# A change to a kernel

A Trainium2 kernel in raw Bass. Each change is traced through the code before it is run; then its result is given, and at the end why.

## The inputs

The reference program's inputs, by name, type and shape:

~~~text
x: float32 [1, 1024, 128]
ctx_1024: float32 [1, 6404, 128]
mask_BxSxS2_bk1: bool [1, 1024, 6404]
L0_xattn_Wq: float32 [128, 128]
L0_xattn_bq: float32 [128]
L0_xattn_Wk: float32 [128, 128]
L0_xattn_bk: float32 [128]
L0_xattn_Wv: float32 [128, 128]
L0_xattn_bv: float32 [128]
L0_xattn_Wo: float32 [128, 128]
L0_xattn_bo: float32 [128]
L0_ffn_gate_w: float32 [8, 128]
L0_ffn_w1: float32 [512, 8, 128]
L0_ffn_b1: float32 [8, 512]
L0_ffn_w2: float32 [128, 8, 512]
L0_ffn_b2: float32 [8, 128]
~~~

## The kernel

This version passes the check below. Parts that the changes do not touch are left out, as marked.

~~~python
import concourse.bass as bass
from concourse import mybir
from contextlib import ExitStack
F32 = mybir.dt.float32
BF16 = mybir.dt.bfloat16
U8 = mybir.dt.uint8
U16 = mybir.dt.uint16
I32 = mybir.dt.int32
U32 = mybir.dt.uint32
ACT = mybir.ActivationFunctionType
ALU = mybir.AluOpType
AX = mybir.AxisListType
P = 128
S, D, H = 1024, 128, 16
HD = D // H
S2 = 6404
E, F = 8, 512
QT = S // P
FT = F // P
T = -(-S2 // P)
PAD = T * P - S2
KW = T * P
SCALE = float(HD) ** -0.5
# ... lines 24 to 29 stand in the diff
ROW = D + 2
XS_CUTS = [(0, 2), (2, 8), (8, 16), (16, NT)]
WST = 1032
COMBOS = [(0, 0), (1, 0), (2, 0), (0, 1), (1, 1), (0, 2), (1, 2)]
Q_RUNS = [(0, 3, 0), (3, 2, 1), (5, 2, 2)]
KEY_RUNS = [(8, 3), (32, 2), (48, 2)]
KEY_DMAS = 2 * len(KEY_RUNS)
G = H // 2
# ... lines 38 to 42 left out
CTX_CUTS = [(1, 12), (12, 24), (24, 36), (36, T)]
def build(nc, x, ctx_in, mask, Wq, bq, Wk, bk, Wv, bv, Wo, bo, gate_w, w1, b1, w2, b2, out):
    with ExitStack() as es:
        def sb(name, shape, dt):
            return es.enter_context(nc.sbuf_tensor(name, shape, dt))
        def sem(name):
            return es.enter_context(nc.semaphore(name))
# ... lines 50 to 53 left out
        mask_u8 = sb("mask_u8", [P, QT, KW], U8)
# ... lines 55 to 57 left out
        arenaB = sb("arenaB", [P, 4, 1024], F32)
        qS = sb("qS", [P, G, S], BF16)
        arenaC = sb("arenaC", [P, 1664], F32)
        wT = sb("wT", [P, 4, D], F32)
# ... lines 62 to 66 left out
        w1T = sb("w1T", [P, E, FT, P], F32)
        w2T = sb("w2T", [P, E, FT, D], F32)
        brow = sb("brow", [1, 4, D], F32)
        ones = sb("ones", [P, 512], F32)
        ident = sb("ident", [P, P], F32)
        identb = sb("identb", [P, P], BF16)
        nbig = sb("nbig", [P, P], BF16)
        maskT = sb("maskT", [P, 2, S], BF16)
        stat = sb("stat", [P, 5, QT], F32)
        keys = sb("keys", [P, G, P], BF16)
        keys_in = sb("keys_in", [P, G, P], BF16)
# ... lines 78 to 80 left out
        headsel = sb("headsel", [P, H], BF16)
        wq_turned = sb("wq_turned", [P, D], F32)
        bq_turned = sb("bq_turned", [1, D], F32)
        qk_col = sb("qk_col", [P, 2], F32)
        bv_all = sb("bv_all", [P, D], F32)
        norms = sb("norms", [H, 4], F32)
# ... lines 87 to 97 stand in the diff
        mparts = peak[:, 384:576].bitcast(BF16).rearrange("p (c k) -> p c k", c=3)
        mpT = peak[:, 576:768].bitcast(BF16).rearrange("p (c k) -> p c k", c=3)
        xn = arenaA[:, 0:1024].rearrange("p (t d) -> p t d", d=D)
# ... lines 101 to 113 left out
        vsumB = arenaC[:, 1473:1601]
        g1 = arenaC[:, 1601:1649].rearrange("p (a t) -> p a t", a=6)
        vsrow = arenaC[0:1, 1344:1472]
        csT = arenaC[:, 1472:1473]
        cbuf = arenaC[:, 1024:1152]
        kparts = arenaC[:, 1152:1344].bitcast(BF16).rearrange("p (c k) -> p c k", c=3)
        kres = arenaC[:, 640:768].rearrange("p (a k) -> p a k", a=1)
        s2row = arenaC[0:1, 768:896]
        vnext = arenaC[:, 896:1024]
        mbf = arenaC[:, 0:512].bitcast(BF16).rearrange("p (t k) -> p t k", t=QT)
# ... lines 124 to 127 left out
        after = ctx_sb[:, :, :].rearrange("p t d -> p (t d)")
        x2 = after[:, 0:1024].rearrange("p (t d) -> p t d", d=D)
        rows = [arenaA[:, ROW * QT * k:ROW * QT * (k + 1)].rearrange("p (t c) -> p t c", c=ROW) for k in range(2)]
# ... lines 131 to 136 left out
        g = after[:, 5120:5888].rearrange("p (a b) -> p a b", a=12)
        epi_e = after[0:E, 3072:4096]
        nmax = early[:, 2688:2720].rearrange("p (a h) -> p a h", a=2)
# ... lines 140 to 145 stand in the diff
        tail = arenaB[:, :, :].rearrange("p a b -> p (a b)")
        before_b = tail[:, 0:64].bitcast(BF16)
        ones_b = tail[:, 64:128].bitcast(BF16)
# ... lines 149 to 153 left out
        fill = w1T[:, :, :, :].rearrange("p e a d -> p (e a d)")[:, 0:3 * ROW].rearrange("p (b c) -> p b c", b=3)
# ... lines 155 to 168 left out
        bank = es.enter_context(nc.psum_tensor("bank", [P, 8, 512], F32))
        maskT_ps = bank[:, 7, :].bitcast(BF16)
        b6 = bank[:, 6, :]
        b7 = bank[:, 7, :]
        sizes = bank[:, 4:6, :].rearrange("p a (t h) -> p (a t) h", h=H)
        names = ("x_in w_in row_in gate_in b1_in b2_in w1_in w2_in ctx_in ctxpad pad const ln sqrt xnT_ps xT_sb "
                 "q_ps q_sb qw qr qzero wt_ps wt_sb wtb_ps wtb_sb and_ cs_ps cs_sb pl_ps pl_sb plan_ready m_cb "
# ... lines 176 to 186 stand in the diff
        @block.sync
        def _(sp):
            sp.dma_start(x_sb[:, :, :], x.rearrange("a (p t) d -> p (a t) d", t=QT)).then_inc(s["x_in"], 16)
            for i, w in enumerate((Wq, Wk, Wv, Wo)):
                sp.dma_start(wraw[:, i, :], w).then_inc(s["w_in"], 16)
# ... lines 192 to 205 stand in the diff
                             qparts[:, part:part + 1, :].broadcast_to([P, reps, S])).then_inc(s["qw"], 16)
            sp.wait_ge(s["qw"], 16 * len(Q_RUNS))
            for half in range(2):
# ... lines 209 to 218 stand in the diff
                for w in range(2):
                    for row, parts in KEY_RUNS:
                        sp.dma_start(keys_in[64 * w + row:64 * w + row + HD * parts, :, :],
                                     kparts_dram.rearrange("c (d g w) k -> w (c d) g k", d=HD, w=2)[w, 0:HD * parts]).then_inc(read, 16)
# ... lines 223 to 234 stand in the diff
                for w in range(2):
                    for c in range(3):
# ... lines 237 to 243 stand in the diff
            sp.dma_start(w2raw, w2).then_inc(s["w2_in"], 16)
            sp.wait_ge(s["fill"], 2)
            for b in range(3):
                sp.dma_start(xs_dram.rearrange("(j s) c -> s j c", s=P)[:, b:NT:3, :],
                             fill[:, b:b + 1, :].broadcast_to([P, len(range(b, NT, 3)), ROW])).then_inc(s["xs_fill"], 16)
            sp.wait_ge(s["scat"], 16 * 2 * QT)
            for k, (j0, j1) in enumerate(XS_CUTS):
# ... lines 251 to 259 left out
        def _(pool):
# ... lines 261 to 265 left out
            nc.gpsimd.affine_select(out=ident[:, :], in_=ident[:, :], compare_op=ALU.not_equal, fill=1.0,
                                    base=0, pattern=[[-1, P]], channel_multiplier=1).then_inc(s["const"], 1)
# ... lines 268 to 273 left out
            nc.gpsimd.affine_select(out=nbig[:, :], in_=nbig[:, :], compare_op=ALU.not_equal, fill=-BIG,
                                    base=0, pattern=[[-1, P]], channel_multiplier=1).then_inc(s["const"], 1)
            nc.gpsimd.affine_select(out=tri[:, :], in_=tri[:, :], compare_op=ALU.is_gt, fill=0.0,
                                    base=0, pattern=[[1, 64]], channel_multiplier=-1).then_inc(s["const"], 1)
            nc.gpsimd.iota(iota_s[:, :], [[1, 64]], base=0, channel_multiplier=0,
                           allow_small_or_imprecise_dtypes=True).then_inc(s["const"], 1)
            nc.gpsimd.iota(iota_p[:, :], [[0, 1]], base=0, channel_multiplier=1,
                           allow_small_or_imprecise_dtypes=True).then_inc(s["const"], 1)
            nc.gpsimd.iota(iota_e[:, :], [[0, QT], [1, E]], base=0, channel_multiplier=0,
                           allow_small_or_imprecise_dtypes=True).then_inc(s["const"], 1)
            nc.gpsimd.memset(mask_u8[:, :, 0:PAD], 1).then_inc(s["pad"], 1)
# ... lines 285 to 290 stand in the diff
                pool.dma_start(qS[64 * w:64 * w + 8, :, :].bitcast(F32),
                               ones_rows.rearrange("p (a q) -> p a q", a=1).broadcast_to([8, G, 512])).then_inc(s["qzero"], 16)
            for w in range(2):
                nc.gpsimd.memset(keys_in[64 * w:64 * w + 8, :, :].bitcast(F32), 0.0).then_inc(s["kzero"], 1)
                pool.wait_ge(s["kzero"], w + 1)
            nc.gpsimd.memset(vcur[:, :, :], 0.0).then_inc(s["vzero"], 1)
            pool.wait_ge(s["vzero"], 1)
            nc.gpsimd.memset(vcur[:, :, HD:HD + 1], 1.0).then_inc(s["vinit"], 1)
            for k in range(len(CTX_CUTS)):
# ... lines 300 to 302 left out
            first = pool.value_load(plan[0:1, 0:1], min_val=0, max_val=T - 1)
            nc.gpsimd.tensor_copy(cbuf[:, :], ctx_sb[:, bass.ds(first, 1), :].rearrange("p a d -> p (a d)")).then_inc(s["cb"], 1)
# ... lines 305 to 310 stand in the diff
                tile = pool.value_load(place, min_val=0, max_val=T - 1)
                pool.wait_ge(ct, i + 1)
                nc.gpsimd.tensor_copy(cbuf[:, :], ctx_sb[:, bass.ds(tile, 1), :].rearrange("p a d -> p (a d)")).then_inc(cb, 1)
                return tile
            def mask_tile(i, tile):
                pool.wait_ge(s["m_qk"], i * 16 + 17)
                nc.gpsimd.tensor_copy(mbf[:, :, :], mask_u8[:, :, bass.ds(tile * P, P)]).then_inc(s["m_mb"], 1)
# ... lines 318 to 323 stand in the diff
                pool.wait_ge(s["m_ct"], n + 2)
                pool.sem_inc(s["pool_at"], 1)
                pool.wait_ge(s["m_mb"], n)
                pool.sem_inc(s["pool_at"], 1)
            nc.gpsimd.memset(fill[:, :, :], 0.0).then_inc(s["fill"], 1)
            pool.wait_ge(s["fill"], 1)
            nc.gpsimd.iota(fill[:, :, ROW - 1].bitcast(I32), [[P, 3]], base=PAIRS, channel_multiplier=1).then_inc(s["fill"], 1)
# ... lines 331 to 337 left out
            nc.gpsimd.affine_select(out=before_b[:, :], in_=before_b[:, :], compare_op=ALU.is_gt, fill=0.0,
                                    base=0, pattern=[[1, P]], channel_multiplier=-1).then_inc(s["tconst"], 1)
            nc.gpsimd.affine_select(out=below[:, :, :], in_=below[:, :, :], compare_op=ALU.is_gt, fill=0.0,
                                    base=0, pattern=[[1, E], [-1, E]], channel_multiplier=0).then_inc(s["tconst"], 1)
            nc.gpsimd.iota(steps_j[:, :, :], [[0, E], [P, QT]], base=0, channel_multiplier=0,
                           allow_small_or_imprecise_dtypes=True).then_inc(s["tconst"], 1)
            pool.wait_ge(s["ac"], n * 8 + 2)
            pool.sem_inc(s["pool_at"], 1)
            nc.gpsimd.iota(tile_idx[:, :, :], [[1, 24], [0, E]], base=0, channel_multiplier=0,
                           allow_small_or_imprecise_dtypes=True).then_inc(s["tconst"], 1)
# ... lines 348 to 350 left out
            nc.gpsimd.tensor_copy(rows[1][:, :, 0:D], xn2).then_inc(s["rows"], 1)
# ... lines 352 to 363 left out
        def layer_norm(dve, xin, xout, scratch, done, sqrt_done):
# ... lines 365 to 369 left out
            mean, var, root, inv, t1 = (stat[:, k, :] for k in range(5))
# ... lines 371 to 392 left out
        def _(dve):
            dve.wait_ge(s["x_in"], 16)
            layer_norm(dve, x_sb[:, :, :], xn, sq, s["ln"], s["sqrt"])
            dve.wait_ge(s["const"], 11)
            nc.vector.tensor_reduce(headsel[:, :], identb[:, :].rearrange("p (d h) -> p h d", d=HD), axis=AX.X, op=ALU.max).then_inc(s["hs"], 1)
            qp = bank[:, 2:4, :].rearrange("p a b -> p (a b)")
            at = {"and": 0, "or": 0}
            def ors(b, t0, t1):
# ... lines 401 to 407 stand in the diff
                                                   ALU.logical_shift_left, ALU.bitwise_or).then_inc(s["and_"], 1)
                    at["and"] += 1
            def folds(b):
                c0, c1 = MASK_CUTS[b]
                w = P // 4
                av = and_acc[:, :].rearrange("p (t w) -> p t w", w=w)[:, c0:c1]
                ov = or_acc.rearrange("p (t w) -> p t w", w=w)[:, c0:c1]
                dve.wait_ge(s["and_"], at["and"])
                nc.vector.tensor_tensor(ov[:, :, 0:w // 2], av[:, :, 0:w // 2], av[:, :, w // 2:w], ALU.bitwise_or).then_inc(s["or_"], 1)
                at["or"] += 1
                dve.wait_ge(s["or_"], at["or"])
                nc.vector.tensor_tensor(av[:, :, 0:w // 2], av[:, :, 0:w // 2], av[:, :, w // 2:w], ALU.bitwise_and).then_inc(s["and_"], 1)
                at["and"] += 1
                w //= 2
                while w > 1:
                    w //= 2
                    dve.wait_ge(s["and_"], at["and"])
                    nc.vector.tensor_tensor(av[:, :, 0:w], av[:, :, 0:w], av[:, :, w:2 * w], ALU.bitwise_and).then_inc(s["and_"], 1)
                    dve.wait_ge(s["or_"], at["or"])
                    nc.vector.tensor_tensor(ov[:, :, 0:w], ov[:, :, 0:w], ov[:, :, w:2 * w], ALU.bitwise_or).then_inc(s["or_"], 1)
                    at["and"] += 1
                    at["or"] += 1
                dve.wait_ge(s["and_"], at["and"])
                dve.wait_ge(s["or_"], at["or"])
                ab = and_acc[:, :].bitcast(U8).rearrange("p (t b) -> p t b", b=P)[:, c0:c1, 0:4]
                ob = or_acc.bitcast(U8).rearrange("p (t b) -> p t b", b=P)[:, c0:c1, 0:4]
                nc.vector.tensor_reduce(cnt4[:, 0, c0:c1], ab, axis=AX.X, op=ALU.add)
                last = nc.vector.tensor_reduce(cnt4[:, 1, c0:c1], ob, axis=AX.X, op=ALU.add)
# ... lines 436 to 455 stand in the diff
            dve.wait_ge(s["pl_sb"], 2)
            nc.vector.tensor_tensor(tcol[0:T, 2:3], tcol[0:T, 0:1], tcol[0:T, 1:2], ALU.subtract).then_inc(s["pl_sb"], 1)
            nc.vector.tensor_reduce(csT[:, :], csums, axis=AX.X, op=ALU.add).then_inc(s["cs_sb"], 1)
            dve.wait_ge(s["bd_ps"], 1)
            nc.vector.tensor_reduce(norms[:, 0:2], bank[0:H, 2, 0:2 * P].rearrange("p (a k) -> p a k", a=2), axis=AX.X, op=ALU.max).then_inc(s["bd"], 1)
            dve.wait_ge(s["bd"], 3)
            nc.vector.tensor_tensor(norms[:, 2:3], norms[:, 0:1], norms[:, 1:2], ALU.mult).then_inc(s["bd"], 1)
# ... lines 463 to 469 left out
            nc.vector.tensor_reduce(bound[:, 0:1], bank[0:1, 4, 0:H], axis=AX.X, op=ALU.max).then_inc(s["bd"], 1)
            dve.wait_ge(s["pl_ps"], 3)
            nc.vector.tensor_copy(plan[0:1, 0:64], b6[0:1, 64:128])
            nc.vector.tensor_scalar(bound[:, 4:5], b6[0:1, 128:129], 0.5, None, ALU.is_lt).then_inc(s["pl_sb"], 1)
            dve.wait_ge(s["pl_sb"], 7)
            nc.vector.tensor_tensor(plan[0:1, 66:67], b6[0:1, 129:130], bound[:, 4:5], ALU.add)
            nc.vector.tensor_scalar(plan[0:1, 64:65], b6[0:1, 128:129], 1.0, None, ALU.max).then_inc(s["pl_sb"], 1)
            dve.wait_ge(s["bd_sqrt"], 1)
            nc.vector.tensor_scalar(bound[:, 2:3], bound[:, 1:2], BOUND / SCALE, None, ALU.is_le).then_inc(s["bd"], 1)
            dve.wait_ge(s["bd"], 6)
# ... lines 480 to 488 stand in the diff
                nc.vector.tensor_copy(cT[:, :], b7[:, 0:P]).then_inc(ctsb, 1)
            def key_parts(i, kv, kch):
                dve.wait_ge(kv, i + 1)
                kt = b7[:, P:2 * P]
                nc.vector.tensor_scalar(kparts[:, 0, :], kt, qk_col[:, 1:2], None, ALU.add).then_inc(kch, 1)
                dve.wait_ge(kch, i * 4 + 1)
                nc.vector.scalar_tensor_tensor(kres[:, 0, :], kt, qk_col[:, 1:2], kparts[:, 0, :], ALU.add, ALU.subtract).then_inc(kch, 1)
                dve.wait_ge(kch, i * 4 + 2)
                nc.vector.tensor_copy(kparts[:, 1, :], kres[:, 0, :]).then_inc(kch, 1)
                dve.wait_ge(kch, i * 4 + 3)
                nc.vector.tensor_tensor(kparts[:, 2, :], kres[:, 0, :], kparts[:, 1, :], ALU.subtract).then_inc(kch, 1)
            def key_copy(i, read, copied):
                dve.wait_ge(read, i * 16 * KEY_DMAS + 16 * KEY_DMAS)
                nc.vector.tensor_copy(keys[:, :, :].bitcast(F32), keys_in[:, :, :].bitcast(F32)).then_inc(copied, 1)
            def parts(i):
                key_parts(i, s["kv"], s["kch"])
# ... lines 505 to 521 stand in the diff
                def key_parts_max(i):
# ... lines 523 to 529 stand in the diff
                        t, hh = u // 2, u % 2
                        dve.wait_ge(s["m_qk"], i * 16 + u + 18)
# ... lines 532 to 540 left out
                    key_copy(i + 1, s["m_kr"], s["m_kc"])
                dve.wait_ge(s["m_max"], n + 1)
                m2 = rmax[:, :, :, :].rearrange("p w g t -> p (w g t)")
                nc.vector.tensor_scalar(mres[:, 0, :], m2, -BIG / 4, -1.0, ALU.max, ALU.mult).then_inc(s["m_fin"], 1)
                dve.wait_ge(s["m_fin"], 1)
                parts3(dve, [mparts[:, k, :] for k in range(3)], mres[:, 0, :], [mres[:, 1, :]], s["m_fin"], 1)
                dve.wait_ge(s["m_finT"], 1)
# ... lines 548 to 555 stand in the diff
                dve.wait_ge(s["m_mb"], n)
                dve.sem_inc(s["dve_at"], 1)
            def mask_in_bf16(i):
                tile = dve.value_load(plan[0:1, bass.ds(i, 1)], min_val=0, max_val=T - 1)
                dve.wait_ge(s["mt"], i + 1)
                nc.vector.tensor_copy(mbf[:, :, :], mask_u8[:, :, bass.ds(tile * P, P)]).then_inc(s["mb"], 1)
            def mask_copy(i):
                dve.wait_ge(s["mt"], i + 2)
                nc.vector.tensor_copy(maskT[:, bass.ds(i % 2, 1), :], maskT_ps.rearrange("p (a q) -> p a q", a=1)).then_inc(s["mc"], 1)
            def value_copy():
                nc.vector.tensor_copy(vcur[:, :, 0:HD], vnext[:, :].rearrange("p (h d) -> p h d", d=HD)).then_inc(s["vc"], 1)
            def add(i, k):
                dve.wait_ge(s["pv"], i * 8 + k + 5)
                dve.wait_ge(s["ac"], i * 8 + k + 2)
# ... lines 570 to 593 stand in the diff
                        add(i, k - 1)
                    if k == 4 and masks:
                        mask_copy(i + 1)
                add(i, 7)
                dve.wait_ge(s["vn"], i + 2)
                value_copy()
            partial = dve.value_load(plan[0:1, 66:67], min_val=0, max_val=T)
# ... lines 601 to 608 left out
            for hf in range(2):
                dve.wait_ge(s["u_ps"], hf + 1)
                U = bank[:, 4 * hf:4 * hf + 4, :].rearrange("p t (k c) -> p (t k) c", c=32)
                c0 = 5 * hf
# ... lines 613 to 684 left out
            nc.vector.tensor_tensor(tiles_upto[0:1, :], tiles_below[0:1, :], n_tiles[0:1, :], ALU.add).then_inc(s["tile_tab"], 1)
            dve.wait_ge(s["tile_tab"], 1)
            nc.vector.tensor_tensor(tile_cmp, tiles_upto[0:1, :].rearrange("p (a e) -> p a e", a=1).broadcast_to([1, 24, E]), tile_idx, ALU.is_le).then_inc(s["tile_tab"], 1)
            dve.wait_ge(s["tile_tab"], 2)
            nc.vector.tensor_reduce(tile_e, tile_cmp, axis=AX.X, op=ALU.add).then_inc(s["tile_tab"], 1)
            dve.wait_ge(s["tile_tab"], 3)
            nc.vector.tensor_scalar(tile_e_i, tile_e, float(E - 1), None, ALU.min).then_inc(s["tile_tab"], 1)
# ... lines 692 to 696 left out
            dve.wait_ge(s["tile_tab"], 4)
# ... lines 698 to 702 left out
                nc.vector.tensor_copy(xsT[:, j % 2, :], bank[:, j % 2, 0:P]).then_inc(s["T_sb"], 1)
# ... lines 704 to 709 left out
                nc.vector.tensor_copy(wst[:, j % 3, 512:1024], w2T[:, bass.ds(e, 1), :, :].rearrange("p x a d -> p (x a d)")).then_inc(s["stg"], 1)
# ... lines 711 to 728 left out
                nc.vector.tensor_tensor(x2, x2, back[k].rearrange("p (t d) -> p t d", d=D), ALU.add).then_inc(s["fin"], 1)
        @block.scalar
        def _(act):
            act.wait_ge(s["row_in"], 64)
            for row, flat in ((0, bq_turned), (1, bk_turned)):
                nc.scalar.activation(flat[:, :].rearrange("p (d h) -> p h d", h=H), brow[0:1, row, :].rearrange("p (h d) -> p h d", d=HD), ACT.Copy).then_inc(s["qk_rows"], 1)
            act.wait_ge(s["wt_ps"], 1)
            nc.scalar.activation(wT[:, :, :], bank[:, 4, :].rearrange("p (a b) -> p a b", a=4), ACT.Copy).then_inc(s["wt_sb"], 1)
# ... lines 737 to 749 stand in the diff
                    for k in range(2):
                        act.wait_ge(s["xnT_ps"], k + 1)
                        nc.scalar.activation(xT[:, 512 * k:512 * k + 512], bank[:, 2 + k, :], ACT.Copy).then_inc(s["xT_sb"], 1)
# ... lines 753 to 759 stand in the diff
                        nc.scalar.activation(q_squares[:, k, :], bank[:, 2 + k, :], ACT.Square, bias=qk_col[:, 0:1]).then_inc(s["qsqr"], 1)
                if c < CHUNKS:
                    w = min(512, KW - 512 * c)
                    act.wait_ge(s["cc_ps"], c + 1)
                    nc.scalar.activation(ctx_cT[:, c % 2, 0:w], bank[:, c % 2, 0:w], ACT.Copy, accum_out=csums[:, c:c + 1]).then_inc(s["cc_sb"], 1)
                if c >= 1:
                    w = min(512, KW - 512 * (c - 1))
                    act.wait_ge(s["kk_ps"], c)
                    if c >= 3:
                        act.wait_ge(s["kn_ps"], c - 2)
                    nc.scalar.activation(squares[:, (c - 1) % 2, 0:w], bank[:, 6 + (c - 1) % 2, 0:w], ACT.Square, bias=qk_col[:, 1:2]).then_inc(s["sqr"], 1)
            act.wait_ge(s["bd"], 5)
# ... lines 772 to 781 stand in the diff
                    act.wait_ge(s["qk"], i * 16 + u + 18)
                    act.wait_ge(s["pv"], i * 8 + u // 2 + 1)
                    nc.scalar.activation(probs[u % 8], bank[:, 2 * BUFS[u]:2 * BUFS[u] + 2, :].rearrange("p a b -> p (a b)"),
                                         ACT.Exp, scale=SCALE).then_inc(s["ex"], 1)
            act.wait_ge(s["ln2"], 6)
            nc.scalar.activation(stat[:, 2, :], stat[:, 1, :], ACT.Sqrt).then_inc(s["sqrt2"], 1)
# ... lines 788 to 803 left out
        def _(pe):
            mm = nc.tensor.matmul
# ... lines 806 to 832 left out
            def query_norms():
                pe.wait_ge(s["hs"], 1)
                pe.wait_ge(s["qsqr"], 2)
                for k in range(2):
                    for t in range(4):
                        last = mm(sizes[:, T + 4 * k + t, :], q_squares[:, k, t * P:(t + 1) * P], headsel[:, :], start=True, stop=True)
                last.then_inc(s["qn_ps"], 1)
# ... lines 840 to 853 stand in the diff
                    if c >= 2:
                        pe.wait_ge(s["cc_sb"], c - 1)
# ... lines 856 to 859 left out
                    last.then_inc(s["cc_ps"], 1)
                if 1 <= c <= CHUNKS:
                    w = min(512, KW - 512 * (c - 1))
                    pe.wait_ge(s["cc_sb"], c)
                    if c >= 3:
                        pe.wait_ge(s["sqr"], c - 2)
                    mm(bank[:, 6 + (c - 1) % 2, 0:w], wk_turned[:, :], ctx_cT[:, (c - 1) % 2, 0:w], start=True, stop=True).then_inc(s["kk_ps"], 1)
# ... lines 867 to 876 stand in the diff
            pe.wait_ge(s["bd"], 2)
            nc.tensor.transpose(bank[0:H, 2, 0:P], nmax[:, 0, :], ident[:, :])
            nc.tensor.transpose(bank[0:H, 2, P:2 * P], nmax[:, 1, :], ident[:, :]).then_inc(s["bd_ps"], 1)
            pe.wait_ge(s["pl_sb"], 3)
            mm(b6[0:T, 3:4], tri[0:T, 0:T], tcol[0:T, 2:3], start=True, stop=True)
            mm(b6[0:T, 4:5], tri[0:T, 0:T], tcol[0:T, 1:2], start=True, stop=False)
            mm(b6[0:T, 4:5], ones[0:T, 0:T], tcol[0:T, 2:3], start=False, stop=True).then_inc(s["pl_ps"], 1)
            pe.wait_ge(s["bd"], 4)
            mm(bank[0:1, 4, 0:H], norms[:, 2:3], ident[0:H, 0:H], start=True, stop=True).then_inc(s["bd_ps"], 1)
            pe.wait_ge(s["pl_sb"], 6)
# ... lines 887 to 894 stand in the diff
            n = pe.value_load(plan[0:1, 64:65], min_val=1, max_val=T)
            def turn(i, cb, ct):
                pe.wait_ge(cb, i + 1)
                nc.tensor.transpose(b7[:, 0:P], cbuf[:, :], ident[:, :]).then_inc(ct, 1)
            def project(i, ctsb, kv, values):
                pe.wait_ge(ctsb, i + 1)
                last = mm(b7[:, P:2 * P], wk_turned[:, :], cT[:, :], start=True, stop=True)
                if values:
                    last = mm(b7[:, 2 * P:3 * P], cT[:, :], wT[:, 2, :], start=True, stop=True)
                last.then_inc(kv, 1)
# ... lines 905 to 920 stand in the diff
                pe.sem_inc(s["m_ct"], 1)
                pe.sem_inc(s["m_qk"], 16)
                pe.sem_inc(s["m_qk"], 1)
                turn(0, s["m_cb"], s["m_ct"])
                project(0, s["m_ctsb"], s["m_kv"], False)
                with pe.Fori(0, n) as i:
                    pe.wait_ge(s["m_kc"], i + 2)
                    pe.wait_ge(s["m_mb"], i + 1)
                    for u in range(16):
                        t, hh = u // 2, u % 2
                        pe.wait_ge(s["m_red"], i * 16 + u + 1)
                        for a in range(2):
                            o = bank[:, 2 * hh + a, :]
                            mm(o, nbig[:, :], mbf[:, t, :].rearrange("p (a k) -> p a k", a=1).broadcast_to([P, 4, P]), start=True, stop=False)
                            for b in range(4):
                                pair, rows = 4 * hh + b, slice(64 * a, 64 * a + 64)
# ... lines 937 to 944 left out
                for c in range(3):
                    last = nc.tensor.transpose(pt[:, c * P:(c + 1) * P], mparts[:, c, :], identb[:, :])
                last.then_inc(s["m_finT"], 1)
                pe.wait_ge(s["m_kch"], n * 4 + 4)
                pe.wait_ge(s["shift"], 96)
                pe.wait_ge(s["kones"], 1)
                pe.sem_inc(s["pe_at"], 1)
# ... lines 952 to 958 stand in the diff
                g, cols = 2 * (kk // 2) + u % 2, slice(512 * (kk % 2), 512 * (kk % 2) + 512)
                if hides:
                    for a in range(2):
                        mm(bank[:, b + a, :], nbig[:, :], maskT[:, bass.ds(tile % 2, 1), cols].rearrange("p a q -> p (a q)"), start=True, stop=False)
                for a in range(2):
                    rows = slice(64 * a, 64 * a + 64)
                    last = mm(bank[:, b + a, :], keys[rows, g, :], qS[rows, g, cols], start=not hides, stop=True, tile_position=(64 * a, 0))
                last.then_inc(s["qk"], 1)
            def values(i, k):
                pe.wait_ge(s["ex"], i * 16 + 2 * k + 5)
# ... lines 969 to 974 stand in the diff
                              probs[(2 * k + j // 2) % 8][:, q:q + 512], start=True, stop=True, tile_position=(0, 32 * j))
                last.then_inc(s["pv"], 1)
            def mask_turn(i):
                pe.wait_ge(s["mb"], i + 1)
# ... lines 979 to 991 stand in the diff
            def tile_steps(i, hides):
                project(i + 1, s["ctsb"], s["kv"], True)
# ... lines 994 to 1083 left out
            first = {j0: k for k, (j0, _) in enumerate(XS_CUTS)}
# ... lines 1085 to 1089 left out
                nc.tensor.transpose(bank[:, j % 2, 0:P], xs_sb[:, j, 0:D], ident[:, :]).then_inc(s["T_ps"], 1)
# ... lines 1091 to 1132 left out
~~~

## The check

Each version is built for the chip and then run in the instruction-level simulator with its race detector on. The run must end, and the outputs must be finite and agree with the reference within bounds. A version can fail by a data race, a semaphore race, a deadlock, NaN or inf, wrong values, a read of memory that it has not written, or a refusal by the build. The simulator fills memory that was never written with NaN and refuses most reads of bytes that still belong to an earlier tile.

## Change 1, to the kernel above

~~~diff
--- before.py
+++ after.py
@@ -24,6 +24,7 @@
 BIG = 2.0 ** 100
 EPS = 1e-5
 MASK_CUTS = [(0, 30), (30, T)]
+ROW_CUTS = [[(0, 2), (2, 4), (4, 6), (6, QT)], [(0, 4), (4, 6), (6, 7), (7, QT)]]
 GATE_STEPS = 18
 PAIRS = 2 * S
 NT = (PAIRS - E) // P + E
@@ -87,11 +88,14 @@
         bound = sb("bound", [1, 5], F32)
         tri = sb("tri", [64, 64], F32)
         iota_s = sb("iota_s", [64, 64], F32)
-        iota_p = sb("iota_p", [64, 1], F32)
+        iota_p = sb("iota_p", [P, 1], F32)
+        shift_rows = sb("shift_rows", [P, 1], F32)
+        shift_col = sb("shift_col", [P, 1], F32)
         hot = sb("hot", [64, 64], F32)
         plan = sb("plan", [1, 72], I32)
         iota_e = sb("iota_e", [P, QT * E], F32)
-        peak = maskT[:, :, :].rearrange("p a q -> p (a q)").bitcast(F32)
+        w1flat = w1T[:, :, :, :].rearrange("p e a d -> p (e a d)")
+        peak = w1flat[:, 512:1536]
         tmax = peak[:, 0:128].rearrange("p (w g t) -> p w g t", g=G, t=QT)
         rmax = peak[:, 768:896].rearrange("p (w g t) -> p w g t", g=G, t=QT)
         mres = peak[:, 128:384].rearrange("p (a k) -> p a k", a=2)
@@ -140,6 +144,8 @@
         csums = early[:, 2720:2720 + CHUNKS]
         q_squares = arenaA[:, 3584:4096].bitcast(BF16).rearrange("p (b k) -> p b k", b=2)
         ones_rows = arenaB[0:8, 0, 0:512]
+        rowkey = arenaB[:, 1:4, :].rearrange("p a b -> p (a b)")
+        pick = w1flat[:, 1632:3168].bitcast(BF16)
         squares = early[:, 2176:2688].bitcast(BF16).rearrange("p (b k) -> p b k", b=2)
         xs_sb = masks_f32[:, 0:NT * ROW].rearrange("p (j c) -> p j c", c=ROW)
         hT = masks_f32[:, 3000:4024].rearrange("p (b t q) -> p b t q", b=2, t=FT)
@@ -176,11 +182,11 @@
                  "m_ct m_ctsb m_kv m_kch m_kw m_kr m_mb m_qk m_red m_max m_fin m_finT m_finsb shift cb ct ctsb kv "
                  "kch kw kr vc mb mt mc vn or_ qk ex pv ac u_ps u_dve cq_ps cq_sb at_ps x2s ln2 sqrt2 x2T_ps "
                  "x2T_sb lg gt gtexp gT_ps gT_sb hps hact yps yacc b2ps outs vinit sp_at pool_at dve_at pe_at hs "
-                 "qn_ps kn_ps bd bd_ps bd_sqrt bd_row kones sqr cc_ps cc_sb kk_ps wk_sb xs_fill fill rows scat T_ps T_sb stg rank_ps slot tile_tab acc0 acc1 fin tconst s2 bias kzero vzero kb_ps kb_sb qk_rows qk_ps qk_sb ones_in qsqr "
+                 "qn_ps kn_ps bd bd_ps bd_sqrt bd_row kones sqr cc_ps cc_sb kk_ps wk_sb xs_fill fill rows scat T_ps T_sb stg rank_ps slot tile_tab acc0 acc1 fin tconst s2 bias kzero vzero kb_ps kb_sb qk_rows qk_ps qk_sb ones_in qsqr rowkey pick scol k0_ps "
                  "kc m_kc").split()
         s = {n: sem(n) for n in names}
         ctx_in_s = [sem(f"ctx_in{k}") for k in range(len(CTX_CUTS))]
-        mask_in = [[None] + [sem(f"mask_in{b}_{t}") for t in range(1, QT)] for b in range(len(MASK_CUTS))]
+        mask_in = [[sem(f"mask_in{b}_{j}") for j in range(len(ROW_CUTS[b]))] for b in range(len(MASK_CUTS))]
         xs_in = [sem(f"xs_in{k}") for k in range(len(XS_CUTS))]
         y_out = [sem(f"y_out{k}") for k in range(3)]
         block = es.enter_context(nc.Block())
@@ -192,14 +198,25 @@
             for i, b in enumerate((bq, bk, bv, bo)):
                 sp.dma_start(brow[0:1, i, :], b.rearrange("(a n) -> a n", a=1)).then_inc(s["row_in"], 16)
             c = ctx_in[0, P - PAD:S2, :].rearrange("(t p) d -> p t d", p=P)
-            for k, (t0, t1) in enumerate(CTX_CUTS):
+            m = mask.rearrange("a (p t) k -> p (a t) k", t=QT)
+            def context(k):
+                t0, t1 = CTX_CUTS[k]
                 sp.dma_start(ctx_sb[:, t0:t1, :], c[:, t0 - 1:t1 - 1, :]).then_inc(ctx_in_s[k], 16)
-            m = mask.rearrange("a (p t) k -> p (a t) k", t=QT)
-            for b, (c0, c1) in enumerate(MASK_CUTS):
+            def mask_rows(b, j):
+                c0, c1 = MASK_CUTS[b]
                 k0 = max(c0 * P, PAD)
-                sp.dma_start(mask_u8[:, 0:2, k0:c1 * P], m[:, 0:2, k0 - PAD:c1 * P - PAD]).then_inc(mask_in[b][1], 16)
-                for t in range(2, QT):
-                    sp.dma_start(mask_u8[:, t, k0:c1 * P], m[:, t, k0 - PAD:c1 * P - PAD]).then_inc(mask_in[b][t], 16)
+                t0, t1 = ROW_CUTS[b][j]
+                sp.dma_start(mask_u8[:, t0:t1, k0:c1 * P], m[:, t0:t1, k0 - PAD:c1 * P - PAD]).then_inc(mask_in[b][j], 16)
+            context(0)
+            context(1)
+            mask_rows(0, 0)
+            mask_rows(0, 1)
+            context(2)
+            context(3)
+            mask_rows(0, 2)
+            mask_rows(0, 3)
+            for j in range(len(ROW_CUTS[1])):
+                mask_rows(1, j)
             sp.wait_ge(s["q_sb"], 4)
             for c, reps, part in Q_RUNS:
                 sp.dma_start(qparts_dram[c:c + reps].rearrange("c p q -> p c q"),
@@ -209,10 +226,10 @@
                 for w in range(2):
                     sp.dma_start(qS[64 * w + 8:64 * w + 64, 4 * half:4 * half + 4, :],
                                  qparts_dram.rearrange("c (d g w) q -> w (c d) g q", d=HD, w=2)[w, :, 4 * half:4 * half + 4]).then_inc(s["qr"], 16)
-            def key_rows(i, chain, written, read, copied):
+            def key_rows(i, first, chain, written, read, copied):
                 sp.wait_ge(chain, i * 4 + 4)
                 sp.dma_start(kparts_dram.rearrange("c p k -> p c k"), kparts[:, :, :]).then_inc(written, 16)
-                sp.wait_ge(written, i * 16 + 16)
+                sp.wait_ge(written, i * 16 + 16 - 16 * first)
                 sp.sem_inc(s["sp_at"], 1)
                 sp.wait_ge(copied, i + 1)
                 sp.sem_inc(s["sp_at"], 1)
@@ -223,12 +240,10 @@
             sp.wait_ge(s["plan_ready"], 1)
             n = sp.value_load(plan[0:1, 64:65], min_val=1, max_val=T)
             partial = sp.value_load(plan[0:1, 66:67], min_val=0, max_val=T)
-            key_rows(0, s["kch"], s["kw"], s["kr"], s["kc"])
             general = sp.value_load(plan[0:1, 65:66], min_val=0, max_val=1)
             with sp.If(general):
-                sp.wait_ge(s["kr"], 16 * KEY_DMAS)
                 with sp.Fori(0, n + 1) as i:
-                    key_rows(i, s["m_kch"], s["m_kw"], s["m_kr"], s["m_kc"])
+                    key_rows(i, 0, s["m_kch"], s["m_kw"], s["m_kr"], s["m_kc"])
                 sp.wait_ge(s["m_kr"], n * 16 * KEY_DMAS + 16 * KEY_DMAS)
                 sp.sem_inc(s["sp_at"], 1)
                 sp.wait_ge(s["m_finsb"], 1)
@@ -237,7 +252,7 @@
                         sp.dma_start(qS[64 * w + c:64 * w + c + 1, :, :].rearrange("a g (t q) -> a (g t) q", q=P),
                                      mpT[64 * w:64 * w + 64, c, :]).then_inc(s["shift"], 16)
             with sp.Fori(1, n + 1) as i:
-                key_rows(i, s["kch"], s["kw"], s["kr"], s["kc"])
+                key_rows(i, 1, s["kch"], s["kw"], s["kr"], s["kc"])
             sp.wait_ge(s["mb"], partial + 1)
             sp.sem_inc(s["sp_at"], 1)
             sp.dma_start(w1raw, w1.rearrange("(a p) e d -> p a e d", p=P)).then_inc(s["w1_in"], 16)
@@ -285,6 +300,16 @@
             nc.gpsimd.memset(ctx_sb[:, 0, :], 0.0).then_inc(s["ctxpad"], 1)
             pool.wait_ge(s["ctxpad"], 1)
             pool.dma_start(ctx_sb[PAD:P, 0, :], ctx_in[0, 0:P - PAD, :]).then_inc(s["ctx_in"], 16)
+            nc.gpsimd.memset(rowkey, -1.0).then_inc(s["rowkey"], 1)
+            pool.wait_ge(s["rowkey"], 1)
+            sources = rowkey.rearrange("p (c g w r) -> p c g w r", c=3, g=G, w=2)
+            for j, (part, _) in enumerate(COMBOS):
+                nc.gpsimd.iota(sources[:, part, :, :, 8 + HD * j:8 + HD * (j + 1)], [[2, G], [1, 2], [H, HD]], base=0, channel_multiplier=0,
+                               allow_small_or_imprecise_dtypes=True).then_inc(s["rowkey"], 1)
+            nc.gpsimd.memset(shift_rows[:, :], 0.0).then_inc(s["rowkey"], 1)
+            pool.wait_ge(s["rowkey"], len(COMBOS) + 2)
+            for w in range(2):
+                nc.gpsimd.memset(shift_rows[64 * w:64 * w + 1, :], 1.0).then_inc(s["rowkey"], 1)
             nc.gpsimd.memset(ones_rows, BF16_ONES).then_inc(s["ones_in"], 1)
             pool.wait_ge(s["ones_in"], 1)
             for w in range(2):
@@ -305,6 +330,7 @@
             nc.gpsimd.memset(s2row[:, :], float(S2)).then_inc(s["s2"], 1)
             pool.wait_ge(s["qw"], 16 * len(Q_RUNS))
             pool.wait_ge(s["qn_ps"], 1)
+            pool.wait_ge(s["kch"], 4)
             nc.gpsimd.memset(arenaA[:, :], 0.0).then_inc(s["ac"], 1)
             n = pool.value_load(plan[0:1, 64:65], min_val=1, max_val=T)
             def tile_in(i, place, cb, ct):
@@ -318,6 +344,7 @@
             general = pool.value_load(plan[0:1, 65:66], min_val=0, max_val=1)
             with pool.If(general):
                 pool.wait_ge(s["ct"], 2)
+                pool.wait_ge(s["mt"], 2)
                 with pool.Fori(0, n) as i:
                     mask_tile(i, tile_in(i, plan[0:1, bass.ds(i, 1)], s["m_cb"], s["m_ct"]))
                 tile_in(n, plan[0:1, 0:1], s["m_cb"], s["m_ct"])
@@ -401,7 +428,9 @@
                 c0, c1 = MASK_CUTS[b]
                 words = slice(c0 * P // 4, c1 * P // 4)
                 for t in range(t0, t1):
-                    dve.wait_ge(mask_in[b][t], 16)
+                    for j, (r0, _) in enumerate(ROW_CUTS[b]):
+                        if r0 in ((0, 1) if t == 1 else (t,)):
+                            dve.wait_ge(mask_in[b][j], 16)
                     if t > 1:
                         dve.wait_ge(s["and_"], at["and"])
                     nc.vector.scalar_tensor_tensor(and_acc[:, words], maskw[:, 0, words] if t == 1 else and_acc[:, words], 1, maskw[:, t, words],
@@ -436,20 +465,24 @@
                 if b == len(MASK_CUTS) - 1:
                     last.then_inc(s["pl_sb"], 1)
             dve.wait_ge(s["pad"], 1)
-            ors(0, 1, 3)
+            ors(0, 1, 4)
+            dve.wait_ge(s["rowkey"], len(COMBOS) + 4)
+            nc.vector.tensor_scalar(pick, rowkey, iota_p[:, :], None, ALU.is_equal).then_inc(s["pick"], 1)
+            ors(0, 4, QT)
+            folds(0)
             dve.wait_ge(s["qk_sb"], 1)
             dve.wait_ge(s["q_sb"], 1)
             nc.vector.scalar_tensor_tensor(qres, qp, qk_col[:, 0:1], qparts[:, 0, :], ALU.add, ALU.subtract).then_inc(s["q_sb"], 1)
-            ors(0, 3, 5)
+            ors(1, 1, 4)
             dve.wait_ge(s["q_sb"], 3)
             nc.vector.tensor_tensor(qparts[:, 2, :], qres, qparts[:, 1, :], ALU.subtract).then_inc(s["q_sb"], 1)
-            ors(0, 5, QT)
-            folds(0)
-            ors(1, 1, QT)
-            folds(1)
+            ors(1, 4, QT)
             dve.wait_ge(s["kn_ps"], CHUNKS)
             nc.vector.tensor_reduce(nmax[:, 0, :], sizes[:, T:T + QT, :].rearrange("p t h -> p h t"), axis=AX.X, op=ALU.max).then_inc(s["bd"], 1)
             nc.vector.tensor_reduce(nmax[:, 1, :], sizes[:, 0:T, :].rearrange("p t h -> p h t"), axis=AX.X, op=ALU.max).then_inc(s["bd"], 1)
+            folds(1)
+            dve.wait_ge(s["kb_ps"], 1)
+            nc.vector.tensor_copy(bv_all[:, :], bank[:, 3, P:2 * P]).then_inc(s["kb_sb"], 1)
             dve.wait_ge(s["pl_ps"], 1)
             nc.vector.tensor_scalar(tcol[0:T, 0:1], b6[0:T, 0:1], 255.0 * 4 * P - 0.5, None, ALU.is_lt)
             nc.vector.tensor_scalar(tcol[0:T, 1:2], b6[0:T, 1:2], 0.5, None, ALU.is_lt).then_inc(s["pl_sb"], 1)
@@ -480,9 +513,9 @@
             nc.vector.tensor_scalar(plan[0:1, 65:66], bound[:, 2:3], -1.0, 1.0, ALU.mult, ALU.add).then_inc(s["bd"], 1)
             nc.vector.scalar_tensor_tensor(bound[:, 3:4], bound[:, 1:2], -1.0, bound[:, 2:3], ALU.mult, ALU.mult).then_inc(s["plan_ready"], 1)
             dve.wait_ge(s["plan_ready"], 1)
-            dve.wait_ge(s["kb_ps"], 1)
-            nc.vector.tensor_copy(bv_all[:, :], bank[:, 3, P:2 * P]).then_inc(s["kb_sb"], 1)
             dve.wait_ge(s["kb_sb"], 1)
+            tile0 = dve.value_load(plan[0:1, 0:1], min_val=0, max_val=T - 1)
+            nc.vector.tensor_copy(mbf[:, :, :], mask_u8[:, :, bass.ds(tile0 * P, P)]).then_inc(s["mb"], 1)
             n = dve.value_load(plan[0:1, 64:65], min_val=1, max_val=T)
             def turned(i, ct, ctsb):
                 dve.wait_ge(ct, i + 2)
@@ -505,17 +538,16 @@
                 nc.vector.tensor_tensor(vnext[:, :], b7[:, 2 * P:3 * P], bv_all[:, :], ALU.add).then_inc(s["vn"], 1)
             dve.sem_inc(s["kc"], 1)
             turned(0, s["ct"], s["ctsb"])
+            dve.wait_ge(s["bd_row"], 1)
+            dve.wait_ge(s["rowkey"], len(COMBOS) + 4)
+            nc.vector.tensor_tensor(shift_col[:, :], bank[:, 4, 64:65], shift_rows[:, :], ALU.mult).then_inc(s["scol"], 1)
             parts(0)
-            dve.wait_ge(s["bd_row"], 1)
-            dve.wait_ge(s["kzero"], 2)
-            nc.vector.tensor_copy(keys_in[0:1, :, :].rearrange("p g k -> p (g k)"), bank[0:1, 4, 64:65].broadcast_to([1, G * P])).then_inc(s["bias"], 1)
+            dve.wait_ge(s["mt"], 2)
+            nc.vector.tensor_copy(maskT[:, 0, :], bank[:, 2, :].bitcast(BF16)).then_inc(s["mc"], 1)
             dve.wait_ge(s["cs_ps"], 1)
-            nc.vector.tensor_copy(vsrow[:, :], bank[0:1, 3, 256:384]).then_inc(s["cs_sb"], 1)
-            dve.wait_ge(s["cs_ps"], 2)
-            nc.vector.tensor_copy(vsumB[:, :], bank[:, 3, 384:512]).then_inc(s["cs_sb"], 1)
+            nc.vector.tensor_copy(vsrow[:, :], b6[0:1, 256:384]).then_inc(s["cs_sb"], 1)
             general = dve.value_load(plan[0:1, 65:66], min_val=0, max_val=1)
             with dve.If(general):
-                dve.wait_ge(s["kw"], 16)
                 nc.vector.memset(rmax[:, :, :, :], -4.0 * BIG).then_inc(s["m_max"], 1)
                 dve.sem_inc(s["m_kc"], 1)
                 dve.sem_inc(s["m_red"], 2)
@@ -523,7 +555,7 @@
                     turned(i, s["m_ct"], s["m_ctsb"])
                     key_parts(i, s["m_kv"], s["m_kch"])
                 key_parts_max(0)
-                dve.wait_ge(s["bias"], 2)
+                dve.wait_ge(s["scol"], 1)
                 key_copy(0, s["m_kr"], s["m_kc"])
                 with dve.Fori(0, n) as i:
                     for u in range(16):
@@ -548,8 +580,10 @@
                 nc.vector.tensor_copy(mpT[:, :, :], bank[:, 0, 0:192].bitcast(BF16).rearrange("p (c q) -> p c q", c=3)).then_inc(s["m_finsb"], 1)
                 dve.wait_ge(s["m_kc"], n + 2)
                 dve.wait_ge(s["shift"], 96)
-                nc.vector.memset(keys_in[0:3, :, :], 1.0)
-                nc.vector.memset(keys_in[64:67, :, :], 1.0).then_inc(s["kones"], 1)
+                for w in range(2):
+                    nc.vector.memset(keys_in[64 * w:64 * w + 3, :, :], 1.0)
+                    last = nc.vector.memset(shift_col[64 * w:64 * w + 3, :], 1.0)
+                last.then_inc(s["kones"], 1)
                 dve.wait_ge(s["kones"], 1)
                 dve.wait_ge(s["m_kw"], n * 16 + 16)
                 dve.sem_inc(s["dve_at"], 1)
@@ -570,24 +604,22 @@
                 a = accU[:, k // 2, 512 * (k % 2):512 * (k % 2) + 512]
                 nc.vector.tensor_tensor(a, bank[:, 6, :], a, ALU.add).then_inc(s["ac"], 1)
             dve.sem_inc(s["ac"], 1)
-            mask_in_bf16(0)
             dve.wait_ge(s["vinit"], 1)
             dve.wait_ge(s["vn"], 1)
             value_copy()
-            mask_copy(0)
-            dve.wait_ge(s["bias"], 2)
-            key_copy(0, s["kr"], s["kc"])
+            dve.wait_ge(s["cs_ps"], 2)
+            nc.vector.tensor_copy(vsumB[:, :], b6[:, 384:512]).then_inc(s["cs_sb"], 1)
             turned(1, s["ct"], s["ctsb"])
+            dve.wait_ge(s["k0_ps"], 1)
             def tile_sums(i, masks):
                 for k in range(8):
                     if k == 0:
-                        dve.wait_ge(s["kw"], i * 16 + 16)
                         parts(i + 1)
                     if k == 1 and masks:
                         mask_in_bf16(i + 1)
                     if k == 6:
                         dve.wait_ge(s["qk"], i * 16 + 33)
-                        key_copy(i + 1, s["kr"], s["kc"])
+                        key_copy(i, s["kr"], s["kc"])
                     if k == 7:
                         turned(i + 2, s["ct"], s["ctsb"])
                     if k >= 1:
@@ -737,13 +769,13 @@
             act.wait_ge(s["wt_sb"], 1)
             for which, turn in ((1, wk_turned), (0, wq_turned)):
                 nc.scalar.activation(turn[:, :].rearrange("p (d h) -> p h d", h=H), wT[:, which, :].rearrange("p (h d) -> p h d", d=HD), ACT.Copy).then_inc(s["wk_sb"], 1)
-            act.wait_ge(s["ln"], 6)
-            nc.scalar.activation(stat[:, 2, :], stat[:, 1, :], ACT.Sqrt).then_inc(s["sqrt"], 1)
             act.wait_ge(s["wt_ps"], 2)
             nc.scalar.activation(gateT[:, :], bank[:, 5, 0:E], ACT.Copy).then_inc(s["wt_sb"], 1)
             nc.scalar.activation(b1T[:, :, :].rearrange("p e a -> p a e"), bank[:, 5, 64:64 + FT * E].rearrange("p (a e) -> p a e", a=FT), ACT.Copy).then_inc(s["wt_sb"], 1)
             act.wait_ge(s["qk_ps"], 1)
             nc.scalar.activation(qk_col[:, :], bank[:, 5, 128:130], ACT.Copy).then_inc(s["qk_sb"], 1)
+            act.wait_ge(s["ln"], 6)
+            nc.scalar.activation(stat[:, 2, :], stat[:, 1, :], ACT.Sqrt).then_inc(s["sqrt"], 1)
             act.wait_ge(s["qk_sb"], 1)
             for c in range(CHUNKS + 1):
                 if c == 3:
@@ -753,7 +785,7 @@
                 if c == 6:
                     act.wait_ge(s["q_ps"], 1)
                     nc.scalar.activation(qparts[:, 0, :], bank[:, 2:4, :].rearrange("p a b -> p (a b)"), ACT.Identity, bias=qk_col[:, 0:1]).then_inc(s["q_sb"], 1)
-                if c == 7:
+                if c == 11:
                     act.wait_ge(s["q_sb"], 2)
                     nc.scalar.activation(qparts[:, 1, :], qres, ACT.Copy).then_inc(s["q_sb"], 1)
                     for k in range(2):
@@ -772,10 +804,14 @@
             nc.scalar.activation(bound[:, 1:2], bound[:, 0:1], ACT.Sqrt, scale=1.02).then_inc(s["bd_sqrt"], 1)
             act.wait_ge(s["plan_ready"], 1)
             n = act.value_load(plan[0:1, 64:65], min_val=1, max_val=T)
+            nc.scalar.preload_act_table(ACT.Exp)
             act.wait_ge(s["bd_row"], 1)
             act.wait_ge(s["kzero"], 2)
-            nc.scalar.activation(keys_in[64:65, :, :].rearrange("p g k -> p (g k)"), bank[64:65, 4, 64:65].broadcast_to([1, G * P]), ACT.Copy).then_inc(s["bias"], 1)
-            nc.scalar.preload_act_table(ACT.Exp)
+            for w in range(2):
+                nc.scalar.activation(keys_in[64 * w:64 * w + 1, :, :].rearrange("p g k -> p (g k)"), bank[64 * w:64 * w + 1, 4, 64:65].broadcast_to([1, G * P]), ACT.Copy).then_inc(s["bias"], 1)
+            act.wait_ge(s["scol"], 1)
+            act.wait_ge(s["k0_ps"], 1)
+            nc.scalar.activation(keys[:, :, :].rearrange("p g k -> p (g k)"), bank[:, 0:2, :].rearrange("p a b -> p (a b)"), ACT.Identity, bias=shift_col[:, :]).then_inc(s["kc"], 1)
             act.sem_inc(s["ex"], 3)
             with act.Fori(0, n) as i:
                 for u in range(16):
@@ -840,14 +876,13 @@
             pe.wait_ge(s["ctx_in"], 16)
             pe.wait_ge(s["qk_sb"], 1)
             pe.wait_ge(s["wk_sb"], 2)
-            pe.wait_ge(s["hs"], 1)
             cuts = {t0: k for k, (t0, _) in enumerate(CTX_CUTS)}
             for c in range(CHUNKS + 2):
                 if c == 3:
                     normed_turn()
                 if c == 5:
                     queries()
-                if c == 8:
+                if c == 12:
                     query_norms()
                 if c < CHUNKS:
                     tiles = range(4 * c, min(4 * c + 4, T))
@@ -867,10 +902,14 @@
                 if c >= 2:
                     w = min(512, KW - 512 * (c - 2))
                     pe.wait_ge(s["sqr"], c - 1)
+                    if c == 2:
+                        pe.wait_ge(s["hs"], 1)
                     for t in range(w // P):
                         last = mm(sizes[:, 4 * (c - 2) + t, :], squares[:, (c - 2) % 2, t * P:(t + 1) * P], headsel[:, :], start=True, stop=True)
                     last.then_inc(s["kn_ps"], 1)
             pe.wait_ge(s["sqr"], CHUNKS)
+            pe.wait_ge(s["q_sb"], 2)
+            mm(bank[:, 3, P:2 * P], ones[0:1, 0:P], brow[0:1, 2, :], start=True, stop=True).then_inc(s["kb_ps"], 1)
             pe.wait_ge(s["pl_sb"], 1)
             mm(b6[0:T, 0:1], cnt4[:, 0, :], ones[:, 0:1], start=True, stop=True)
             mm(b6[0:T, 1:2], cnt4[:, 1, :], ones[:, 0:1], start=True, stop=True).then_inc(s["pl_ps"], 1)
@@ -887,8 +926,6 @@
             mm(b6[0:1, 64:128], iota_p[0:T, :], hot[0:T, :], start=True, stop=True)
             mm(b6[0:1, 128:129], tcol[0:T, 0:1], ones[0:T, 0:1], start=True, stop=True)
             mm(b6[0:1, 129:130], tcol[0:T, 2:3], ones[0:T, 0:1], start=True, stop=True).then_inc(s["pl_ps"], 1)
-            pe.wait_ge(s["q_sb"], 2)
-            mm(bank[:, 3, P:2 * P], ones[0:1, 0:P], brow[0:1, 2, :], start=True, stop=True).then_inc(s["kb_ps"], 1)
             pe.wait_ge(s["plan_ready"], 1)
             mm(bank[:, 4, 64:65], ones[0:1, 0:P], bound[0:1, 3:4], start=True, stop=True).then_inc(s["bd_row"], 1)
             pe.wait_ge(s["pl_sb"], 8)
@@ -905,16 +942,16 @@
             pe.sem_inc(s["ct"], 1)
             turn(0, s["cb"], s["ct"])
             project(0, s["ctsb"], s["kv"], True)
-            pe.wait_ge(s["kb_sb"], 1)
             pe.wait_ge(s["cs_sb"], 1)
-            mm(bank[0:1, 3, 256:384], csT[:, :], wT[:, 2, :], start=True, stop=True).then_inc(s["cs_ps"], 1)
-            pe.wait_ge(s["cs_sb"], 2)
-            pe.wait_ge(s["s2"], 1)
-            mm(bank[:, 3, 384:512], ones[0:1, 0:P], vsrow[0:1, :], start=True, stop=False)
-            mm(bank[:, 3, 384:512], s2row[0:1, :], brow[0:1, 2, :], start=False, stop=True).then_inc(s["cs_ps"], 1)
+            mm(b6[0:1, 256:384], csT[:, :], wT[:, 2, :], start=True, stop=True).then_inc(s["cs_ps"], 1)
+            pe.sem_inc(s["mt"], 1)
+            pe.wait_ge(s["mb"], 1)
+            for t in range(QT):
+                last = nc.tensor.transpose(bank[:, 2, :].bitcast(BF16)[:, t * P:(t + 1) * P], mbf[:, t, :], identb[:, :])
+            last.then_inc(s["mt"], 1)
             general = pe.value_load(plan[0:1, 65:66], min_val=0, max_val=1)
             with pe.If(general):
-                pe.wait_ge(s["cs_sb"], 3)
+                pe.wait_ge(s["mc"], 1)
                 pe.wait_ge(s["vn"], 1)
                 pe.wait_ge(s["qr"], 64)
                 pe.wait_ge(s["qzero"], 32)
@@ -952,7 +989,6 @@
             pe.sem_inc(s["pv"], 4)
             pe.sem_inc(s["qk"], 16)
             pe.sem_inc(s["qk"], 1)
-            pe.sem_inc(s["mt"], 1)
             def scores(i, u, ui, tile, hides):
                 pe.wait_ge(s["ex"], i * 16 + ui + 4 - AGO[u])
                 kk, b = u // 2, 2 * BUFS[u]
@@ -969,6 +1005,7 @@
                 pe.wait_ge(s["ac"], i * 8 + k + 2)
                 if k == 0:
                     pe.wait_ge(s["vc"], i + 1)
+                    pe.wait_ge(s["cs_sb"], 3)
                 for j in range(4):
                     q = 512 * (j % 2)
                     last = mm(bank[32 * j:32 * j + 32, 6, :], vcur[:, 4 * (k // 2) + j, :],
@@ -979,13 +1016,23 @@
                 for t in range(QT):
                     last = nc.tensor.transpose(maskT_ps[:, t * P:(t + 1) * P], mbf[:, t, :], identb[:, :])
                 last.then_inc(s["mt"], 1)
-            pe.wait_ge(s["vn"], 1)
-            mask_turn(0)
+            pe.wait_ge(s["kch"], 4)
+            pe.wait_ge(s["pick"], 1)
+            for part in range(3):
+                for gg in range(G):
+                    at = (part * G + gg) * P
+                    last = mm(bank[:, gg // 4, gg % 4 * P:(gg % 4 + 1) * P], pick[:, at:at + P], kparts[:, part, :], start=(part == 0), stop=(part == 2))
+            last.then_inc(s["k0_ps"], 1)
+            pe.wait_ge(s["cs_sb"], 2)
+            pe.wait_ge(s["s2"], 1)
+            mm(b6[:, 384:512], ones[0:1, 0:P], vsrow[0:1, :], start=True, stop=False)
+            mm(b6[:, 384:512], s2row[0:1, :], brow[0:1, 2, :], start=False, stop=True).then_inc(s["cs_ps"], 1)
             pe.wait_ge(s["qr"], 64)
             pe.wait_ge(s["qzero"], 32)
-            pe.wait_ge(s["cs_sb"], 3)
+            pe.wait_ge(s["vn"], 1)
             pe.wait_ge(s["kc"], 2)
             pe.wait_ge(s["mc"], 1)
+            pe.wait_ge(s["bias"], 2)
             for u in range(3):
                 scores(0, u, u, 0, True)
             turn(1, s["cb"], s["ct"])
~~~

### Trace

1. Hunks in order.
- `ROW_CUTS`: row groups of the mask DMAs.
- `iota_p` grows to P partitions; new `shift_rows`, `shift_col`; `peak` moves from `maskT` to `w1flat[:, 512:1536]`.
- `rowkey` = arenaB[:, 1:4, :] (3072 fp32); `pick` = w1flat[1632:3168] as bf16 (3072 elements).
- New semaphores `rowkey pick scol k0_ps`; `mask_in` has one semaphore per row group.
- SP: context and mask DMAs interleaved; `key_rows` gains `first`; the tile-0 round trip and the `kr` wait are removed.
- Pool: fills `rowkey` and `shift_rows`; waits `kch`>=4 before the `arenaA` memset; waits `mt`>=2 in the general branch.
- DVE: new `ors` waits; `pick` built; reordering of `ors`, `folds` and the `bv_all` copy; `mbf` copy, `shift_col`, `maskT[:, 0]` from bank 2; `vsrow` and `vsumB` from b6; `kw` waits removed, `k0_ps` wait added; `key_copy(i, ...)`.
- ACT: Sqrt moved, c == 11, both `keys_in` rows, `keys` from banks 0 and 1.
- PE: c == 12, `hs` wait moved, `kb_ps` matmul earlier, mask transposes into bank 2, `cs_ps` matmuls into b6, and 24 selection matmuls into banks 0 and 1.

2. Aliases in `w1flat`. `fill` is columns 0:390, `peak` 512:1536, `pick` 1632:3168. These are disjoint and lie below 4096. `rowkey` starts at column 1024 of arenaB, clear of `ones_rows` (0:512). The new tensors add 8 bytes per partition.

3. Semaphore `rowkey`. The memset gives 1, seven iotas give 8, the `shift_rows` memset gives 9 = len(COMBOS)+2, and two single-row memsets give 11 = len(COMBOS)+4. DVE waits for 11, the full count. The iota ranges are r = 8+8j : 16+8j for j = 0..6, so 8:64, disjoint, with values 2g + w + 16d <= 127. `iota_p` is covered by DVE's earlier `const`>=11.

4. `ors` waits. For b = 0, t = 1 has r0 in (0, 1), which gives group 0 (rows 0, 1); t = 2, 4 and 6 take groups 1, 2 and 3; odd rows come with their groups. For b = 1, t = 1 takes rows 0..3, then t = 4, 6 and 7 take theirs. Every row has landed before its read.

5. Deadlock among the moved q steps? KW = 51·128 = 6528, so CHUNKS = 13 by the 512 step; the definition is left out. ACT at c = 11 waits `q_sb`>=2, which DVE raises after `folds(0)` and ACT's c = 6. PE at c = 12 waits `qsqr`>=2 from ACT's c = 11, which needs nothing later from PE. PE at c = 2 waits `hs`, which needs only the layer norm and the Sqrt, now after the `qk_col` copy. No cycle shows.

6. Bank 3. The `kb_ps` matmul writes bank 3 after `q_sb`>=2 (the `qres` read is done) and after `query_norms` waited `qsqr`>=2 (ACT's squares are done). DVE copies after `kb_ps`>=1. Closed by those waits.

7. Key loop counts. In `Fori(1, n+1)` with first = 1, i = 1 waits `kch`>=8, then `kw`>=16, then `kc`>=2. `kc` is 1 from DVE's `sem_inc` and 2 from ACT's `keys` write. DVE's `key_copy(0)` waits `kr`>=96, the first six DMAs, which matches. At i = n the `kw` wait is 16n, with n writes done.

With the `kw` wait removed, is `parts(i+1)` ordered after SP's read of `kparts`? For i >= 1, `key_copy(i-1)` waited on `kr`, and those DMAs were issued after the `kw` wait. For i = 0 the reader is PE, covered by `dve.wait_ge(s["k0_ps"], 1)`.

8. Bank 2 and `mbf`. The transposes follow `bd`>=4 (the `norms` reduce of bank 2 is done) and `mb`>=1. `mt` is 1 from `sem_inc` and 2 from the last transpose; DVE waits for 2. The scores wait `mc`>=1 before they write. b6 columns 256:384 are written, read after `cs_ps`>=1; columns 384:512 are written after `cs_sb`>=2 and read after `cs_ps`>=2; `values` waits `cs_sb`>=3. Bank 4 is read by DVE for `shift_col` after `bd_row`, and by ACT for the `keys_in` rows after the same `bd_row` and `kzero`.

Are these two reads ordered? ACT waits `scol` only after its two copies, and DVE does not wait `bias`. DVE now reads all 128 partitions; ACT reads partitions 0 and 64. The Trainium skill, "PSUM — Partial Sum Buffer", states that ScalarE and VectorE on one bank and quadrant collide, read against read included. The old code kept them in quadrants 0 and 2. The overlap is possible, but depends on timing, and the skill does not say whether the simulator's detector flags two reads.

9. The selection matmuls. The loop runs `part` outside and `gg` inside, with `start=(part == 0)`. Bank 0 holds gg = 0..3 at columns 0:128, 128:256, 256:384 and 384:512, all 128 partitions. The Trainium skill, "PSUM — Partial Sum Buffer", states that a first matmul clears the written-bits of the whole 2 KiB bank on the quadrants it writes, and that a later matmul without the flag overwrites where the bit is clear.
- part 0, gg 0: clears bank 0, sets columns 0:128.
- part 0, gg 1: clears bank 0, sets 128:256; gg 0's bits are gone.
- part 0, gg 2 and gg 3 do the same; only 384:512 stays set.
- Bank 1 behaves alike for gg 4..7; only gg 7 keeps its bits.
- part 1, gg 0: bits clear, so it overwrites; the part-0 result is lost. The same holds for gg 1, 2, 4, 5 and 6. Only gg 3 and gg 7 add.
- part 2: all bits set, all add.

10. What is lost. Part 0 of `pick` is non-zero for COMBOS with first element 0: j = 0, 3 and 5, rows 8:16, 32:40 and 48:56 of each half. Part 1's `pick` columns for those rows come from `rowkey` = -1, so they are zero, and the overwrite stores 0 there. The leading bf16 part of the keys vanishes for 12 of 16 heads on the first context tile. ACT copies this into `keys`, and tile 0's scores use it. The scores for those heads become nearly k-free, the shift row still bounds the exponent from above, and the values stay finite. No unwritten byte is read, since part 0 wrote every column. On the chip these bits decide, so the error appears on every schedule.

11. General branch, briefly. `m_kw` counts with first = 0 are as before. The removed `kw`>=16 wait guarded SP's read of tile-0 `kparts`, which no longer exists. The branch does rewrite `kparts` before PE's selection; the lines that restore or order it are left out. `shift_col` rows are set to 1.0 before `kones`, while ACT waits `k0_ps`, which PE raises after its `kones` wait.

12. Weighing. On the chip, step 9's lost accumulation is certain on every schedule and corrupts one tile's keys for three quarters of the heads. The bank 4 read pair of step 8 is only possible, though a report there would come earlier in the run. Only one tile of up to 51 is affected, so the error might stay inside the bounds, but it affects most heads for every query. The forecast is finite wrong values.

Verdict before the run: it gives wrong values (chance of passing: 10 in 100).

### Result

The version failed with a data race.

~~~text
PsumBankConflict: PSUM bank conflict (core 0): DVE READ(bank) and the earlier Activation READ(bank) both use PSUM bank 4, partitions 0-31, and nothing orders them: the earlier instruction is Activation instruction #43 and engine DVE is only synchronized with Activation instructions through #42.
Prior Instruction I-2186 : ACT Activation wait:S[kzero]>=2 out=[dt.bfloat16@keys_in_set:[[1024, 1], [1, 1024]]] in=[dt.float32@bank_set+2112:[[4096, 1], [0, 1024]], 0, 1, 0] func=ActivationFunctionType.Copy  update:S[bias]++1
Current Instruction I-757 : DVE TensorTensor wait:S[rowkey]>=11 out=[dt.float32@shift_col_set:[[1, 128], [1, 1]]] in=[dt.float32@bank_set+2112:[[4096, 128], [1, 1]], dt.float32@shift_rows_set:[[1, 128], [1, 1]]] op=AluOpType.mult  update:S[scol]++1
  Fil
~~~

## Trying a fix

Step 8 found this: Activation #43 (I-2186) reads bank 4, partitions 0-31; DVE's I-757, synchronized through #42, waits no `bias`. Waiting there also restores `bias` before the general branch's `key_copy(0)`. Step 9's lost sums need `part` innermost. The message is cut after "Fil".

~~~diff
--- before.py
+++ after.py
@@ -540,4 +540,5 @@
             turned(0, s["ct"], s["ctsb"])
             dve.wait_ge(s["bd_row"], 1)
+            dve.wait_ge(s["bias"], 2)
             dve.wait_ge(s["rowkey"], len(COMBOS) + 4)
             nc.vector.tensor_tensor(shift_col[:, :], bank[:, 4, 64:65], shift_rows[:, :], ALU.mult).then_inc(s["scol"], 1)
@@ -1019,6 +1020,6 @@
             pe.wait_ge(s["kch"], 4)
             pe.wait_ge(s["pick"], 1)
-            for part in range(3):
-                for gg in range(G):
+            for gg in range(G):
+                for part in range(3):
                     at = (part * G + gg) * P
                     last = mm(bank[:, gg // 4, gg % 4 * P:(gg % 4 + 1) * P], pick[:, at:at + P], kparts[:, part, :], start=(part == 0), stop=(part == 2))
~~~

Both ACT reads finish before DVE reads bank 4; they need only `bd_row` and `kzero`, neither behind `scol`, so no cycle appears. Each group of three matmuls now ends before the next start clears the bank's bits, and finished data stays. The count of `k0_ps` is unchanged. The remaining risk is a later fault that the stop hid, perhaps in memory shared through left-out lines; a pass is more likely. Chance of passing: 77 in 100.

The patched version passed the check.

The run confirms that the patched version passes; it was not run on a chip. The patch cures the fault, as both ACT reads now precede DVE's. DVE gives up overlapping `shift_col` with those copies. No run isolated the general branch's `bias` order or the swapped loops, so neither is proven alone. "they need only `bd_row` and `kzero`" omits ACT's earlier `plan_ready` wait, also not behind `scol`.

## Why change 1 failed

The rule comes from the message and from the Trainium skill, "PSUM — Partial Sum Buffer": two engines may not use one bank and quadrant at once, read against read included. Before the change the readers were unordered too, but disjoint quadrants protected them: DVE read partition 0 and ACT partition 64. A run on a chip could be harmed whenever the reads overlap: that page reports a collision error and wrong data.

The trace in hindsight. Step 8 found the pair and cited the rule, then set it aside: "The overlap is possible, but depends on timing". The printed waits showed that the order is missing on every schedule, and a missing order is what the race detector reports.

Step 12 then ranked the pair as "only possible", while admitting that its report "would come earlier in the run". A race report stops the run before any output is compared, so it ranked first.

Steps 9 and 10 named a second fault, the interleaved `start=(part == 0)` groups in banks 0 and 1. Their counts hold, but the run stopped earlier, so that effect was not shown by a run. The patched version makes `part` the inner loop and does not have that fault.

Step 5 says that `hs` "needs only the layer norm and the Sqrt", but DVE also waits `const` >= 11 before it; this did not decide the result.

Step 11 missed that the general branch's wait on `bias` became a wait on `scol`, which DVE itself raises. That left `key_copy(0)` unordered against ACT's writes to `keys_in`; the patched version's earlier wait on `bias` covers it.

Step 11 also said that the lines that restore or order `kparts` are left out, but two are printed: Pool's last `tile_in(n, plan[0:1, 0:1], s["m_cb"], s["m_ct"])` brings the first tile back, and PE waits `m_kch` >= n * 4 + 4 before its selection matmuls.

To carry over. When a change widens or moves a PSUM access, list the bank and 32-partition quadrants of every access by other engines, and look for a semaphore chain between them. An unordered ScalarE and VectorE pair in one quadrant of one bank is a fault even when both only read, and it ranks ahead of a later wrong value.
